# A change to a kernel

A Trainium2 kernel in raw Bass. Each change is traced through the code before it is run; then its result is given, and at the end why.

## The inputs

From the reference program:

~~~python
kernel_name = 'mk_sandwich_d1_jaxref_r4_087db0'
_drawn_inputs = setup_inputs
def setup_inputs(seed: int=0):
    np.random.seed(seed)
    _w = jnp.asarray
    def _L0_attn_setup():
        import jax, jax.numpy as jnp
        import numpy as np
        N_EMBED = 512
        N_HEAD = 16
        HEAD_DIM = N_EMBED // N_HEAD
        def _rotate(x):
            x1, x2 = jnp.split(x, 2, axis=-1)
            return jnp.concatenate((-x2, x1), axis=-1)
        key = jax.random.key(seed)
        k1, k2, k3 = jax.random.split(key, 3)
        B, T = (2, 512)
        x = jax.random.normal(k1, (B, T, N_EMBED), dtype=jnp.float32)
        w_attn = jax.random.normal(k2, ((N_HEAD + 2) * HEAD_DIM, N_EMBED), dtype=jnp.float32) * 0.02
        w_out = jax.random.normal(k3, (N_EMBED, N_EMBED), dtype=jnp.float32) * 0.02
        return {'x': x, 'w_attn': w_attn, 'w_out': w_out}
    _L0_attn_in = _L0_attn_setup()
    def _L0_ffn_setup():
        import jax, jax.numpy as jnp
        import numpy as np
        key = jax.random.key(seed)
        k1, k2, k3, k4 = jax.random.split(key, 4)
        B, S, D_IN, D_OUT = (4, 1024, 512, 512)
        x = jax.random.normal(k1, (B, S, D_IN), dtype=jnp.float32)
        weight = jax.random.normal(k2, (D_OUT, D_IN), dtype=jnp.float32) * 0.02
        scale_weight = jax.random.uniform(k3, (D_OUT,), dtype=jnp.float32, minval=0.5, maxval=1.5)
        bias = jax.random.normal(k4, (D_OUT,), dtype=jnp.float32) * 0.02
        return {'x': x, 'weight': weight, 'scale_weight': scale_weight, 'bias': bias}
    _L0_ffn_in = _L0_ffn_setup()
    _d = {'L0_attn_x': _L0_attn_in['x'], 'L0_attn_w_attn': _L0_attn_in['w_attn'], 'L0_attn_w_out': _L0_attn_in['w_out'], 'L0_ffn_weight': _L0_ffn_in['weight'], 'L0_ffn_scale_weight': _L0_ffn_in['scale_weight'], 'L0_ffn_bias': _L0_ffn_in['bias']}
    _x0 = _d['L0_attn_x']
    _d['L0_attn_x'] = jax.random.normal(jax.random.fold_in(jax.random.key(seed), 1), (1, 2048, 512), dtype=_x0.dtype)
    del _x0
    return _d
def setup_inputs(seed=0):
    import zlib
    import numpy as np
    out = dict(_drawn_inputs(seed))
    spreads = {}
    factors = {}
    for name, (base, spread) in spreads.items():
        noise = np.random.default_rng([zlib.crc32(name.encode()), seed]).standard_normal(out[name].shape)
        drawn = base * np.exp(spread * noise) if base else spread * noise
        out[name] = jnp.asarray(drawn.astype(out[name].dtype))
    for name, factor in factors.items():
        out[name] = (out[name] * factor).astype(out[name].dtype)
    return out
~~~

## The kernel

This version passes the check below. Parts that the changes do not touch are left out, as marked.

~~~python
from contextlib import ExitStack
import concourse.bass as bass
from concourse import mybir
F32 = mybir.dt.float32
F32R = mybir.dt.float32r
ALU = mybir.AluOpType
ACT = mybir.ActivationFunctionType
AX = mybir.AxisListType
P = 128
T = 2048
E = 512
D = 32
H = E // D
QKV = E + 2 * D
KE = E // P
TILES = T // P
QB = 512
NQB = T // QB
UT = QB // P
HG = P // D
NG = NQB * H // HG
KC = T // P
KB = T // QB
QROWS = 3 * D
MROW = QROWS
AROWS = QROWS + 2
SCALE = float(D) ** -0.5
EPS = 1e-5
PV_LAG = 4
PRING = 8
MAXUNITS = HG * UT * KB // 2
MAX_PLAN = [0, 1, 2, 4, 1, 3, 2, 4, 2, 4, 2, 4, 2, 1, 0, 0]
assert sum(MAX_PLAN) == MAXUNITS and len(MAX_PLAN) == KC
TAKE_STEP = PV_LAG
TURN_STEP = KC - 2
FILLS = 3
def build(nc, x, w_qkv_t, w_out_t, w_ffn_t, ffn_scale, ffn_bias, cos, sin, eye, out):
    x_t = x.rearrange("b (t p) e -> p (b t) e", p=P)
    out_t = out.rearrange("b (t p) e -> p (b t) e", p=P)
    with ExitStack() as ctx:
        def sb(name, shape, dt=F32):
            return ctx.enter_context(nc.sbuf_tensor(name, shape, dt))
        def psum(name, shape):
# ... lines 44 to 101 stand in the diff
        den_ps = psum("den_ps", [P, QB])
# ... lines 103 to 117 stand in the diff
        rotated = sem("rotated")
        q_turned = sem("q_turned")
        hi_taken = sem("hi_taken")
        lo_taken = sem("lo_taken")
        q_filled = [[sem(f"q_filled{b}_{h}") for h in range(HG)] for b in range(2)]
# ... lines 123 to 130 left out
        exp_done = sem("exp_done")
        pv_done = sem("pv_done")
        pairs_summed = sem("pairs_summed")
        den_done = sem("den_done")
# ... lines 135 to 164 stand in the diff
        def span(eng, first, last, end, body, start=0):
            first = max(first, start)
            for i in range(start, first):
                body(i)
            if end - last > first:
                with eng.Fori(first, end - last) as i:
                    body(i)
            for i in range(max(first, end - last), end):
# ... lines 173 to 178 stand in the diff
            return not isinstance(tile, int) or 0 <= tile < TILES
        block = ctx.enter_context(nc.Block())
        @block.sync
        def _(sp):
            def load_x(t, u):
                sp.dma_start(x_in[:, u, :], x_t[:, bass.ds(t, 1), :]).then_inc(x_loaded[u], 16)
# ... lines 185 to 191 stand in the diff
                for u in range(4):
# ... lines 193 to 199 stand in the diff
            def fill(g, b):
                for h in range(HG):
                    rows = slice(h * D, (h + 1) * D)
                    for at, part in enumerate((q_hi, q_hi, q_lo)):
                        sp.dma_start(q_op[at * D:(at + 1) * D, b, h, :].bitcast(F32),
                                     part[rows, bass.ds(g, 1), :]).then_inc(q_filled[b][h], 16)
            def fill_max(g, b):
                sp.wait_ge(neg_taken, g + 1)
                sp.dma_start(q_op[MROW:MROW + 2, b, :, :].rearrange("r h (u q) -> r (h u) q", u=UT).bitcast(F32),
                             neg_t[:].bitcast(F32)).then_inc(m_filled, 16)
            sp.wait_ge(hi_taken, 2 * UT)
            sp.wait_ge(lo_taken, 2 * UT)
            fill(0, 0)
            fill_max(0, 0)
            def turn(j):
                for b in range(2):
                    g = 2 * j + b
                    if isinstance(g, int) and g == 0:
                        sp.wait_ge(hi_taken, 2 * TILES)
                        sp.wait_ge(lo_taken, 2 * TILES)
                    if isinstance(g, int) and g + 1 == NG:
                        break
                    wait(sp, qk_done, HG * KC * g)
# ... lines 223 to 254 stand in the diff
                for i in range(KC):
                    n = j * KC + i
                    wait(pool, exp_done, 2 * HG * (n + 1))
                    wait(pool, den_done, n - 1)
# ... lines 259 to 264 stand in the diff
                    s = 4 * j + u
                    if has(s - 1):
                        t, r = s - 1, (u - 1) % 4
                        pool.wait_ge(y_normed, t + 1)
                        pool.wait_ge(xe_loaded[r], 16 * ((j if r < 3 else j - 1) + 1))
                        wait(pool, xl2_ready, t - 3)
                        wait(pool, o_ready, t - 3)
                        nc.gpsimd.tensor_tensor(x1[:, r, :], xe_in[:, r, :], yn[:, (u - 1) % 2, :],
# ... lines 273 to 285 stand in the diff
                    if has(t + 1):
# ... lines 287 to 293 stand in the diff
                                             ACT.Copy).then_inc(v_taken, 1)
                    if has(t - 1):
                        act.wait_ge(q_turned, t)
                        nc.scalar.activation(q_hi[q_part(t - 1, (u - 1) % 4)].bitcast(F32R),
                                             o_ps[:].rearrange("p (q n) -> p q n", q=KE), ACT.Copy).then_inc(hi_taken, 1)
# ... lines 299 to 324 stand in the diff
                    for h in range(HG):
                        act.wait_ge(qk_done, HG * n + h + 1)
                        if h == 0:
                            wait(act, pv_done, n - PRING + 1)
                            wait(act, pairs_summed, j * KC + (i // 2 - PRING // 2 + 1))
                        nc.scalar.activation(probs[:, i % PRING, h * QB:(h + 1) * QB], s_ps[:, h % 2, :],
                                             ACT.Exp, scale=SCALE).then_inc(exp_done, 1)
                    if c == TURN_STEP and not (isinstance(j, int) and 2 * j + b + 1 == NG):
# ... lines 333 to 389 stand in the diff
                            nc.vector.tensor_tensor(
# ... lines 391 to 418 stand in the diff
                    dve.wait_ge(mx_done, n + 1)
                    nc.vector.tensor_reduce(max_part[:, k // 2, k % 2:k % 2 + 1], mx_ps[:, k % 2, :], AX.X,
                                            ALU.max).then_inc(mx_reduced, 1)
            def negate(g):
                n = HG * UT
                dve.wait_ge(mx_reduced, (g + 1) * MAXUNITS)
                wait(dve, neg_turned, g)
                nc.vector.tensor_reduce(neg_max[:], max_part[:], AX.X, ALU.max, negate=True).then_inc(neg_ready, 1)
                dve.wait_ge(neg_ready, g + 1)
                nc.vector.tensor_copy(neg_parts[:, 0:n].bitcast(F32R), neg_max[:]).then_inc(neg_split, 1)
                dve.wait_ge(neg_split, 2 * g + 1)
                nc.vector.tensor_tensor(neg_parts[:, n:2 * n].bitcast(F32R), neg_max[:], neg_parts[:, 0:n],
# ... lines 431 to 443 stand in the diff
                for b in range(2):
                    g = 2 * j + b
                    more = not (isinstance(g, int) and g + 1 == NG)
                    before = not (isinstance(g, int) and g == 0)
                    first = 0
                    for c in range(KC):
# ... lines 450 to 452 left out
                            if MAX_PLAN[c] and first == MAXUNITS:
                                negate(g + 1)
                        if c == TAKE_STEP and before:
# ... lines 456 to 512 stand in the diff
            def turn_tile(dst, src):
# ... lines 514 to 521 stand in the diff
                    if has(t + 1):
                        v = (u + 1) % 4
                        pe.wait_ge(normed, t + 2)
                        wait(pe, xT_ready, t)
                        turn_tile(s_ps[:, v % 2, :], xln[:, v, :]).then_inc(x_turned, 1)
                    if has(t):
# ... lines 528 to 537 stand in the diff
                        pe.wait_ge(rotated, 2 * t)
                        wait(pe, lo_taken, 2 * t - 2)
                        turn_tile(o_ps[:], q_rot[:, v, :])
                        nc.tensor.transpose(den_ps[0:QROWS, 0:P], k3[:, v, :], ident[:]).then_inc(q_turned, 1)
            span(pe, 1, 2, NQB + 1, slots_a, start=-1)
            def max_unit(g, b, k, fills):
                h, u, keys = k // (2 * UT), k // 2 % UT, k % 2 * 2 * QB
                if k % (2 * UT) == 0:
                    pe.wait_ge(q_filled[b][h], 16 * FILLS * fills)
                wait(pe, mx_reduced, g * MAXUNITS + k - 1)
                for half in range(2):
                    mm = nc.tensor.matmul(mx_ps[:, k % 2, half * QB:(half + 1) * QB],
                                          q_op[0:QROWS, b, h, u * P:(u + 1) * P],
                                          k_op[0:QROWS, keys + half * QB:keys + (half + 1) * QB],
                                          start=True, stop=True)
                mm.then_inc(mx_done, 1)
            def turn_max(g):
                pe.wait_ge(neg_split, 2 * (g + 1))
                nc.tensor.transpose(mx_ps[0:2 * HG * UT, 0, 0:P], neg_parts[:], ident[:]).then_inc(neg_turned, 1)
            def scores(n, b, c, h):
                wait(pe, exp_done, HG * n + h - 1)
                nc.tensor.matmul(s_ps[:, h % 2, :], k_op[:, c * P:(c + 1) * P], q_op[:, b, h, :],
                                 start=True, stop=True).then_inc(qk_done, 1)
            def weighted_sum(n, c):
                pe.wait_ge(exp_done, HG * (n + 1))
                for h in range(HG):
                    last = nc.tensor.matmul(o_ps[h * D:(h + 1) * D, :], v_sb[:, c, :],
                                            probs[:, c % PRING, h * QB:(h + 1) * QB],
                                            start=(c == 0), stop=(c == KC - 1))
                last.then_inc(pv_done, 1)
            def total(n, i):
                pe.wait_ge(pairs_summed, n + 1)
                for h in range(HG):
                    last = nc.tensor.matmul(den_ps[h * D:(h + 1) * D, :], ones[:],
                                            pair_sum[:, i % 2, h * QB:(h + 1) * QB],
                                            start=(i == 0), stop=(i == KC // 2 - 1))
                last.then_inc(den_done, 1)
            def lagged(g, c):
                if c == 0:
                    wait(pe, o_taken, g)
                weighted_sum(g * KC + c, c)
            def lagged_total(g, c):
                if c % 2:
                    if c == 1:
                        wait(pe, den_taken, g)
                    total(g * (KC // 2) + c // 2, c // 2)
            pe.wait_ge(const_set, 3)
            pe.wait_ge(lo_taken, 2 * TILES)
            pe.wait_ge(hi_taken, 2 * TILES)
# ... lines 587 to 589 left out
            def turn(j):
                for b in range(2):
# ... lines 592 to 595 left out
                    for c in range(KC):
# ... lines 597 to 602 left out
                        else:
                            late = (g - 1, KC + c - PV_LAG) if not (isinstance(g, int) and g == 0) else None
# ... lines 605 to 607 left out
                        n = g * KC + c
# ... lines 609 to 622 left out
                        unit()
                        assert not units
            span(pe, 1, 1, PAIRS, turn)
# ... lines 626 to 633 stand in the diff
                    if has(s - 3):
                        t = s - 3
                        pe.wait_ge(xl2_ready, t + 1)
# ... lines 637 to 655 stand in the diff
    import numpy as np
    import concourse.bacc as bacc
    from concourse.bass_utils import run_bass_kernel_spmd
    pos = (10000.0 ** ((-2.0 * np.arange(0, D, 2) - 1.0) / D)).astype(np.float32)
# ... lines 660 to 662 left out
    def by_tile(a):
        return np.ascontiguousarray(a.reshape(TILES, P, D).transpose(1, 0, 2))
    arrays = {
        "x": np.ascontiguousarray(inputs["L0_attn_x"]),
        "w_qkv_t": np.ascontiguousarray(np.asarray(inputs["L0_attn_w_attn"]).T),
        "w_out_t": np.ascontiguousarray(np.asarray(inputs["L0_attn_w_out"]).T),
# ... lines 669 to 681 left out
~~~

## The check

Each version is built for the chip and then run in the instruction-level simulator with its race detector on. The run must end, and the outputs must be finite and agree with the reference within bounds. A version can fail by a data race, a semaphore race, a deadlock, NaN or inf, wrong values, a read of memory that it has not written, or a refusal by the build. The simulator fills memory that was never written with NaN and refuses most reads of bytes that still belong to an earlier tile.

## Change 1, to the kernel above

~~~diff
--- before.py
+++ after.py
@@ -44,58 +44,66 @@
             return ctx.enter_context(nc.psum_tensor(name, shape, F32))
         def sem(name):
             return ctx.enter_context(nc.semaphore(name))
-        wout = sb("wout", [P, KE, E])
+        bias_b = sb("bias_b", [P, E])
+        wout_hi = sb("wout_hi", [P, KE, E], F32R)
+        wout_lo = sb("wout_lo", [P, KE, E], F32R)
         wffn = sb("wffn", [P, KE, E])
-        bias_b = sb("bias_b", [P, E])
-        scale_b = sb("scale_b", [P, E])
-        cos_sb = sb("cos_sb", [P, TILES, D])
-        sin_sb = sb("sin_sb", [P, TILES, D])
         ident = sb("ident", [P, P])
         ones = sb("ones", [P, D])
         eps = sb("eps", [P, 1])
         q_hi = sb("q_hi", [P, NG, QB])
         q_lo = sb("q_lo", [P, NG, QB])
-        att = q_hi
+        att_hi, att_lo = q_hi, q_lo
         k_op = sb("k_op", [AROWS, T], F32R)
-        q_op = sb("q_op", [AROWS, 2, HG, QB], F32R)
         v_sb = sb("v_sb", [P, KC, D])
-        probs = sb("probs", [P, PRING, HG * QB])
-        pair_sum = sb("pair_sum", [P, 2, HG * QB])
-        wqkv = pair_sum[:].rearrange("p b n -> p (b n)")[:, 0:KE * QKV].rearrange("p (k n) -> p k n", k=KE)
+        neg_parts = sb("neg_parts", [P, 2 * HG * UT])
+        neg_t = sb("neg_t", [2 * HG * UT, P], F32R)
         max_part = sb("max_part", [P, HG * UT, KB // 2])
         neg_max = sb("neg_max", [P, HG * UT])
-        neg_parts = sb("neg_parts", [P, 2 * HG * UT])
-        neg_t = sb("neg_t", [2 * HG * UT, P], F32R)
         o_sb = sb("o_sb", [P, QB])
         den_sb = sb("den_sb", [P, QB])
         rden = sb("rden", [P, QB])
-        def room(slot, n, size=E):
-            return probs[:, slot, 0:n * size].rearrange("p (n e) -> p n e", n=n)
-        x_in = room(0, 4)
-        xln = room(2, 4)
-        xT = room(3, 2)
-        q_rot = probs[:, 3, 2 * E:4 * E].rearrange("p (n e) -> p n e", n=2)
-        rot_a = room(4, 1, E + D)[:, 0, :]
-        rot_b = probs[:, 4, 1024:1024 + E + D]
-        k3 = probs[:, 5, 0:2 * QROWS].rearrange("p (n e) -> p n e", n=2)
-        xe_in = room(0, 4)
-        x1 = room(1, 4)
-        yn = probs[:, 2, 0:2 * E].rearrange("p (n e) -> p n e", n=2)
-        xl2 = probs[:, 2, 2 * E:4 * E].rearrange("p (n e) -> p n e", n=2)
-        x2T = probs[:, 3, 0:2 * E].rearrange("p (n e) -> p n e", n=2)
-        zb = probs[:, 3, 2 * E:4 * E].rearrange("p (n e) -> p n e", n=2)
-        att_t = room(4, 4)
-        zn = probs[:, 5, 0:2 * E].rearrange("p (n e) -> p n e", n=2)
-        o_t = probs[:, 5, 2 * E:4 * E].rearrange("p (n e) -> p n e", n=2)
-        st_a = sb("st_a", [P, 4, 6])
-        mv_a = sb("mv_a", [P, 4, 2])
-        sd_a = sb("sd_a", [P, 4])
-        rs_a = sb("rs_a", [P, 4])
-        st_e = sb("st_e", [P, 3, 6])
-        mv_e = sb("mv_e", [P, 3, 2, 2])
-        sd_e = sb("sd_e", [P, 3, 2])
-        rs_e = sb("rs_e", [P, 3, 2])
-        nm_e = sb("nm_e", [P, 2])
+        st = sb("st", [P, 4, 4, 6])
+        mv = sb("mv", [P, 4, 4, 2])
+        sd = sb("sd", [P, 4, 4])
+        rs = sb("rs", [P, 4, 4])
+        nm = sb("nm", [P, 4, 4])
+        with ExitStack() as scope:
+            def sc(name, shape, dt=F32):
+                return scope.enter_context(nc.sbuf_tensor(name, shape, dt))
+            wffn_hi = sc("wffn_hi", [P, KE, E], F32R)
+            x2T_hi = sc("x2T_hi", [P, 2, E], F32R)
+            x2T_lo = sc("x2T_lo", [P, 2, E], F32R)
+            att_t = sc("att_t", [P, 4, 2, E], F32R)
+            xe_in = sc("xe_in", [P, 4, E])
+            wffn_lo = sc("wffn_lo", [P, KE, E], F32R)
+            x1 = sc("x1", [P, 4, E])
+            yn = sc("yn", [P, 2, E])
+            xl2 = sc("xl2", [P, 2, E])
+            zb = sc("zb", [P, 2, E])
+            zn = sc("zn", [P, 2, E])
+            o_t = sc("o_t", [P, 4, E])
+        q_op = sb("q_op", [AROWS, 2, HG, QB], F32R)
+        with ExitStack() as scope:
+            def sa(name, shape, dt=F32):
+                return scope.enter_context(nc.sbuf_tensor(name, shape, dt))
+            x_in = sa("x_in", [P, 4, E])
+            xln = sa("xln", [P, 4, E])
+            xT_hi = sa("xT_hi", [P, 2, E], F32R)
+            xT_lo = sa("xT_lo", [P, 2, E], F32R)
+            q_rot = sa("q_rot", [P, 2, E])
+            k3 = sa("k3", [P, 2, QROWS])
+            rot_a = sa("rot_a", [P, 2, E + D])
+            rot_b = sa("rot_b", [P, 2, E + D])
+            wqkv = sa("wqkv", [P, KE, QKV])
+            wqkv_hi = sa("wqkv_hi", [P, KE, QKV], F32R)
+            wqkv_lo = sa("wqkv_lo", [P, KE, QKV], F32R)
+            wout = sa("wout", [P, KE, E])
+            scale_b = sa("scale_b", [P, E])
+            cos_sb = sa("cos_sb", [P, TILES, D])
+            sin_sb = sa("sin_sb", [P, TILES, D])
+        probs = sb("probs", [P, PRING, HG * QB])
+        pair_sum = sb("pair_sum", [P, 2, HG * QB])
         s_ps = psum("s_ps", [P, 2, QB])
         mx_ps = psum("mx_ps", [P, 2, 2 * QB])
         o_ps = psum("o_ps", [P, QB])
@@ -103,15 +111,20 @@
         w_loaded = sem("w_loaded")
         t_loaded = sem("t_loaded")
         e_loaded = sem("e_loaded")
+        wout_loaded = sem("wout_loaded")
         x_loaded = [sem(f"x_loaded{u}") for u in range(4)]
         const_set = sem("const_set")
         scaled = sem("scaled")
+        w_split = sem("w_split")
+        wout_split = sem("wout_split")
         inverse_a = sem("inverse_a")
+        coef_a = sem("coef_a")
         products = sem("products")
         stats_a = sem("stats_a")
         std_a = sem("std_a")
         normed = sem("normed")
         x_turned = sem("x_turned")
+        xT_hi_ready = sem("xT_hi_ready")
         xT_ready = sem("xT_ready")
         qkv_done = sem("qkv_done")
         v_taken = sem("v_taken")
@@ -135,30 +148,27 @@
         o_taken = sem("o_taken")
         den_taken = sem("den_taken")
         den_inv = sem("den_inv")
+        att_whole = sem("att_whole")
         att_ready = sem("att_ready")
         xe_loaded = [sem(f"xe_loaded{i}") for i in range(4)]
         att_loaded = [sem(f"att_loaded{i}") for i in range(4)]
         y_done = sem("y_done")
-        y_stat = sem("y_stat")
-        y_std = sem("y_std")
-        y_inv = sem("y_inv")
-        y_coef = sem("y_coef")
+        stat_e = [sem(f"stat_e{n}") for n in range(3)]
+        std_e = [sem(f"std_e{n}") for n in range(3)]
+        inverse_e = [sem(f"inverse_e{n}") for n in range(3)]
+        coef_e = [sem(f"coef_e{n}") for n in range(3)]
         y_normed = sem("y_normed")
         x1_ready = sem("x1_ready")
-        x1_stat = sem("x1_stat")
-        x1_std = sem("x1_std")
-        x1_coef = sem("x1_coef")
         xl2_ready = sem("xl2_ready")
         x2_turned = sem("x2_turned")
+        x2T_hi_ready = sem("x2T_hi_ready")
         x2T_ready = sem("x2T_ready")
         z_done = sem("z_done")
         z_biased = sem("z_biased")
-        z_stat = sem("z_stat")
-        z_std = sem("z_std")
-        z_coef = sem("z_coef")
         zn_ready = sem("zn_ready")
         o_ready = sem("o_ready")
-        stored = [sem("stored0"), sem("stored1")]
+        wffn_split = sem("wffn_split")
+        stored = [sem(f"stored{i}") for i in range(4)]
         def wait(eng, s, n):
             if not isinstance(n, int) or n > 0:
                 eng.wait_ge(s, n)
@@ -173,6 +183,7 @@
                 body(i)
         PAIRS = NG // 2
         SLOT_CHUNKS = NQB + 1
+        TAIL = PRING // 2
         def q_part(t, u):
             return (slice(None), bass.ds(t - u, HG), slice(u * P, (u + 1) * P))
         def has(tile):
@@ -185,7 +196,7 @@
             for u in range(4):
                 load_x(u, u)
             sp.dma_start(ident[:], eye).then_inc(t_loaded, 16)
-            sp.dma_start(wqkv, w_qkv_t.rearrange("(k p) n -> p k n", p=P)).then_inc(w_loaded, 16)
+            sp.dma_start(wqkv[:], w_qkv_t.rearrange("(k p) n -> p k n", p=P)).then_inc(w_loaded, 16)
             sp.dma_start(cos_sb[:], cos).then_inc(t_loaded, 16)
             sp.dma_start(sin_sb[:], sin).then_inc(t_loaded, 16)
             def reload(j):
@@ -193,7 +204,7 @@
                     sp.wait_ge(normed, 4 * j + u - 3)
                     load_x(4 * j + u, u)
             span(sp, 2, 0, NQB, reload, start=1)
-            sp.dma_start(wout[:], w_out_t.rearrange("(k p) n -> p k n", p=P)).then_inc(e_loaded, 16)
+            sp.dma_start(wout[:], w_out_t.rearrange("(k p) n -> p k n", p=P)).then_inc(wout_loaded, 16)
             sp.dma_start(wffn[:], w_ffn_t.rearrange("(k p) n -> p k n", p=P)).then_inc(e_loaded, 16)
             sp.dma_start(scale_b[:], ffn_scale.partition_broadcast(P)).then_inc(e_loaded, 16)
             sp.dma_start(bias_b[:], ffn_bias.partition_broadcast(P)).then_inc(e_loaded, 16)
@@ -223,32 +234,46 @@
                     fill(g + 1, 1 - b)
                     fill_max(g + 1, 1 - b)
             span(sp, 1, 1, PAIRS, turn)
-            sp.wait_ge(att_ready, NG)
-            sp.wait_ge(pv_done, NG * KC)
-            sp.wait_ge(pairs_summed, NG * KC // 2)
+            sp.wait_ge(pv_done, NG * KC - TAIL)
+            sp.wait_ge(pairs_summed, (NG * KC - TAIL) // 2)
             def slots(j):
                 for u in range(4):
                     s = 4 * j + u
                     if has(s):
+                        if u == 0:
+                            sp.wait_ge(att_ready, 2 * HG * (j + 1))
+                        wait(sp, y_done, s - 3)
+                        for at, part in enumerate((att_hi, att_lo)):
+                            sp.dma_start(att_t[:, u, at, :].rearrange("p (q n) -> p q n", q=KE).bitcast(F32),
+                                         part[:, bass.ds(4 * j, 4), u * P:(u + 1) * P]).then_inc(att_loaded[u], 16)
                         wait(sp, x1_ready, s - 3)
-                        wait(sp, y_done, s - 3)
                         sp.dma_start(xe_in[:, u, :], x_t[:, bass.ds(s, 1), :]).then_inc(xe_loaded[u], 16)
-                        src = att[:, bass.ds(4 * j, 4), u * P:(u + 1) * P]
-                        sp.dma_start(att_t[:, u, :].rearrange("p (q n) -> p q n", q=KE), src).then_inc(att_loaded[u], 16)
-                    if has(s - 4):
-                        sp.wait_ge(o_ready, s - 3)
-                        sp.dma_start(out_t[:, bass.ds(s - 4, 1), :], o_t[:, u % 2, :]).then_inc(stored[u % 2], 16)
-            span(sp, 1, 1, SLOT_CHUNKS, slots)
+                    if has(s - 8):
+                        sp.wait_ge(o_ready, s - 7)
+                        sp.dma_start(out_t[:, bass.ds(s - 8, 1), :], o_t[:, u, :]).then_inc(stored[u], 16)
+            span(sp, 2, 2, SLOT_CHUNKS + 1, slots)
             for s in stored:
-                sp.wait_ge(s, 16 * TILES // 2)
+                sp.wait_ge(s, 16 * TILES // 4)
         @block.gpsimd
         def _(pool):
             nc.gpsimd.memset(ones[:], 1.0).then_inc(const_set, 1)
             nc.gpsimd.memset(eps[:], EPS).then_inc(const_set, 1)
             pool.wait_ge(const_set, 2)
             nc.gpsimd.memset(k_op[MROW:MROW + 2, :].bitcast(F32), 1.0).then_inc(const_set, 1)
-            pool.wait_ge(e_loaded, 64)
-            pool.wait_ge(const_set, 3)
+            def slots_a(j):
+                for u in range(4):
+                    t = 4 * j + u
+                    v = u % 2
+                    pool.wait_ge(products, 3 * t + 3)
+                    wait(pool, q_turned, t - 1)
+                    nc.gpsimd.tensor_tensor(q_rot[:, v, :], rot_a[:, v, 0:E], rot_b[:, v, 0:E],
+                                            ALU.add).then_inc(rotated, 1)
+                    nc.gpsimd.tensor_tensor(k3[:, v, :].rearrange("p (n d) -> p n d", n=3),
+                                            rot_a[:, v, E:E + D].unsqueeze(1).to_broadcast([P, 3, D]),
+                                            rot_b[:, v, E:E + D].unsqueeze(1).to_broadcast([P, 3, D]),
+                                            ALU.add).then_inc(rotated, 1)
+            span(pool, 1, 0, NQB, slots_a)
+            pool.wait_ge(e_loaded, 48)
             for k in range(KE):
                 nc.gpsimd.tensor_tensor(wffn[:, k, :], wffn[:, k, :], scale_b[:], ALU.mult).then_inc(scaled, 1)
             def turn(j):
@@ -259,6 +284,8 @@
                     c = 2 * i % PRING
                     nc.gpsimd.tensor_tensor(pair_sum[:, i % 2, :], probs[:, c, :], probs[:, c + 1, :],
                                             ALU.add).then_inc(pairs_summed, 1)
+            pool.wait_ge(wout_split, 2)
+            pool.wait_ge(q_turned, TILES)
             span(pool, 1, 1, PAIRS, turn)
             def slots(j):
                 for u in range(4):
@@ -273,13 +300,22 @@
                                                 ALU.add).then_inc(x1_ready, 1)
                     if has(s - 4):
                         pool.wait_ge(zn_ready, s - 3)
-                        wait(pool, stored[u % 2], 16 * (2 * j - 2 + u // 2))
-                        nc.gpsimd.tensor_tensor(o_t[:, u % 2, :], x1[:, u, :], zn[:, u % 2, :],
+                        wait(pool, stored[u], 16 * (j - 1))
+                        nc.gpsimd.tensor_tensor(o_t[:, u, :], x1[:, u, :], zn[:, u % 2, :],
                                                 ALU.add).then_inc(o_ready, 1)
             span(pool, 1, 1, SLOT_CHUNKS, slots)
         @block.scalar
         def _(act):
             act.wait_ge(const_set, 3)
+            def split_hi(hi, whole, done):
+                nc.scalar.activation(hi[:], whole[:], ACT.Copy).then_inc(done, 1)
+            def standard(k, slot, stat, done, n):
+                act.wait_ge(stat, n)
+                nc.scalar.activation(sd[:, k, slot:slot + 1], mv[:, k, slot, 1:2], ACT.Sqrt,
+                                     bias=eps[:, 0:1]).then_inc(done, 1)
+            def normed_to(dst, src, k, slot, done):
+                nc.scalar.activation(dst, src, ACT.Identity, bias=nm[:, k, slot:slot + 1],
+                                     scale=rs[:, k, slot:slot + 1]).then_inc(done, 1)
             def slots_a(j):
                 for u in range(4):
                     t = 4 * j + u
@@ -287,7 +323,15 @@
                         v = (u + 1) % 2
                         act.wait_ge(x_turned, t + 2)
                         wait(act, qkv_done, t)
-                        nc.scalar.activation(xT[:, v, :], s_ps[:, v, :], ACT.Copy).then_inc(xT_ready, 1)
+                        nc.scalar.activation(xT_hi[:, v, :], s_ps[:, v, :], ACT.Copy).then_inc(xT_hi_ready, 1)
+                    if has(t + 3):
+                        v = (u + 3) % 4
+                        act.wait_ge(coef_a, t + 4)
+                        wait(act, x_turned, t)
+                        normed_to(xln[:, v, :], x_in[:, v, :], 0, v, normed)
+                    if isinstance(t, int) and t == -1:
+                        act.wait_ge(w_loaded, 16)
+                        split_hi(wqkv_hi, wqkv, w_split)
                     if has(t):
                         act.wait_ge(qkv_done, t + 1)
                         nc.scalar.activation(v_sb[:, bass.ds(t, 1), :], mx_ps[:, u % 2, E + D:QKV].unsqueeze(1),
@@ -299,26 +343,36 @@
                         nc.scalar.activation(k_op[0:QROWS, bass.ds((t - 1) * P, P)],
                                              den_ps[0:QROWS, 0:P], ACT.Copy).then_inc(hi_taken, 1)
                     if has(t + 4):
-                        act.wait_ge(stats_a, t + 5)
-                        nc.scalar.activation(sd_a[:, u:u + 1], mv_a[:, u, 1:2], ACT.Sqrt,
-                                             bias=eps[:, 0:1]).then_inc(std_a, 1)
+                        standard(0, u, stats_a, std_a, t + 5)
             span(act, 1, 2, NQB + 1, slots_a, start=-1)
+            act.wait_ge(wout_loaded, 16)
+            split_hi(wout_hi, wout, wout_split)
             act.wait_ge(lo_taken, 2 * TILES)
             act.wait_ge(q_turned, TILES)
+            act.wait_ge(wout_split, 2)
+            act.wait_ge(scaled, KE)
             def take_max(g):
                 act.wait_ge(neg_turned, g + 1)
                 wait(act, m_filled, 16 * g)
                 nc.scalar.activation(neg_t[:], mx_ps[0:2 * HG * UT, 0, 0:P], ACT.Copy).then_inc(neg_taken, 1)
             def take(g):
                 act.wait_ge(pv_done, (g + 1) * KC)
-                wait(act, att_ready, g)
+                wait(act, att_ready, 2 * g)
                 nc.scalar.activation(o_sb[:], o_ps[:], ACT.Copy).then_inc(o_taken, 1)
                 act.wait_ge(den_done, (g + 1) * KC // 2)
                 nc.scalar.activation(den_sb[:], den_ps[:], ACT.Copy).then_inc(den_taken, 1)
             take_max(0)
+            def round_att(g):
+                act.wait_ge(att_whole, g + 1)
+                nc.scalar.activation(att_hi[:, bass.ds(g, 1), :].bitcast(F32R), o_sb[:].unsqueeze(1),
+                                     ACT.Copy).then_inc(att_ready, 1)
             def turn(j):
                 for i in range(2 * KC):
                     b, c = divmod(i, KC)
+                    if isinstance(j, int) and j == PAIRS - 1 and b == 1 and c == 1:
+                        split_hi(wffn_hi, wffn, wffn_split)
+                    if c == TAKE_STEP + 2 and not (isinstance(j, int) and j == 0 and b == 0):
+                        round_att(2 * j + b - 1)
                     if c == TAKE_STEP and not (isinstance(j, int) and j == 0 and b == 0):
                         take(2 * j + b - 1)
                     n = j * 2 * KC + i
@@ -333,57 +387,73 @@
                         take_max(2 * j + b + 1)
             span(act, 1, 1, PAIRS, turn)
             take(NG - 1)
-            def std(stat, done, k, t, r):
-                act.wait_ge(stat, t + 1)
-                nc.scalar.activation(sd_e[:, k, r:r + 1], mv_e[:, k, r, 1:2], ACT.Sqrt,
-                                     bias=eps[:, 0:1]).then_inc(done, 1)
+            round_att(NG - 1)
             def slots(j):
                 for u in range(4):
                     s = 4 * j + u
                     if has(s - 1):
-                        std(y_stat, y_std, 0, s - 1, (u - 1) % 2)
+                        standard(1, (u - 1) % 4, stat_e[0], std_e[0], s)
                     if has(s - 2):
-                        std(x1_stat, x1_std, 1, s - 2, u % 2)
+                        standard(2, (u - 2) % 4, stat_e[1], std_e[1], s - 1)
                     if has(s - 3):
+                        r = (u - 3) % 2
                         act.wait_ge(x2_turned, s - 2)
                         wait(act, z_done, s - 4)
-                        nc.scalar.activation(x2T[:, (u - 3) % 2, :], s_ps[:, (u - 3) % 2, :],
-                                             ACT.Copy).then_inc(x2T_ready, 1)
+                        nc.scalar.activation(x2T_hi[:, r, :], s_ps[:, r, :], ACT.Copy).then_inc(x2T_hi_ready, 1)
+                    if has(s - 1):
+                        r = (u - 1) % 2
+                        act.wait_ge(coef_e[0], s)
+                        wait(act, x1_ready, s - 2)
+                        normed_to(yn[:, r, :], mx_ps[:, r, 0:E], 1, (u - 1) % 4, y_normed)
+                    if has(s - 2):
+                        act.wait_ge(coef_e[1], s - 1)
+                        wait(act, x2_turned, s - 3)
+                        normed_to(xl2[:, u % 2, :], x1[:, (u - 2) % 4, :], 2, (u - 2) % 4, xl2_ready)
                     if has(s - 4):
-                        std(z_stat, z_std, 2, s - 4, u % 2)
-                    if has(s - 1):
-                        act.wait_ge(y_coef, s)
-                        wait(act, x1_ready, s - 2)
-                        nc.scalar.activation(yn[:, (u - 1) % 2, :], mx_ps[:, (u - 1) % 2, 0:E], ACT.Identity,
-                                             bias=nm_e[:, (u - 1) % 2:(u - 1) % 2 + 1],
-                                             scale=rs_e[:, 0, (u - 1) % 2:(u - 1) % 2 + 1]).then_inc(y_normed, 1)
+                        standard(3, u, stat_e[2], std_e[2], s - 3)
+                        act.wait_ge(coef_e[2], s - 3)
+                        wait(act, o_ready, s - 4)
+                        normed_to(zn[:, u % 2, :], zb[:, u % 2, :], 3, u, zn_ready)
             span(act, 1, 1, SLOT_CHUNKS, slots)
         @block.vector
         def _(dve):
+            def split_lo(lo, whole, hi, done):
+                nc.vector.tensor_tensor(lo, whole, hi.bitcast(F32), ALU.subtract).then_inc(done, 1)
+            def statistics(k, slot, src, stat):
+                nc.vector.bn_stats(st[:, k, slot, :], src)
+                nc.vector.drain()
+                nc.vector.bn_aggr(mv[:, k, slot, :], st[:, k, slot, :]).then_inc(stat, 1)
+            def coefficients(k, slot, std, inverse, coef, n):
+                dve.wait_ge(std, n)
+                nc.vector.reciprocal(rs[:, k, slot:slot + 1], sd[:, k, slot:slot + 1]).then_inc(inverse, 1)
+                dve.wait_ge(inverse, n)
+                nc.vector.tensor_scalar(nm[:, k, slot:slot + 1], mv[:, k, slot, 0:1], rs[:, k, slot:slot + 1], -1.0,
+                                        ALU.mult, ALU.mult).then_inc(coef, 1)
             def slots_a(j):
                 for u in range(4):
                     t = 4 * j + u
                     if has(t + 3):
-                        v = (u + 3) % 4
-                        dve.wait_ge(std_a, t + 4)
-                        nc.vector.reciprocal(rs_a[:, v:v + 1], sd_a[:, v:v + 1]).then_inc(inverse_a, 1)
-                        dve.wait_ge(inverse_a, t + 4)
-                        wait(dve, x_turned, t)
-                        nc.vector.tensor_scalar(xln[:, v, :], x_in[:, v, :], mv_a[:, v, 0:1], rs_a[:, v:v + 1],
-                                                ALU.subtract, ALU.mult).then_inc(normed, 1)
+                        coefficients(0, (u + 3) % 4, std_a, inverse_a, coef_a, t + 4)
+                    if has(t + 1):
+                        v = (u + 1) % 2
+                        dve.wait_ge(xT_hi_ready, t + 2)
+                        split_lo(xT_lo[:, v, :], s_ps[:, v, :], xT_hi[:, v, :], xT_ready)
+                    if isinstance(t, int) and t == -1:
+                        dve.wait_ge(w_split, 1)
+                        split_lo(wqkv_lo[:], wqkv[:], wqkv_hi[:], w_split)
                     if has(t):
-                        n = H + 1
+                        n, v = H + 1, u % 2
                         src = mx_ps[:, u % 2, 0:E + D]
                         halves = src.rearrange("p (h two d) -> p h two d", two=2, d=D // 2)
-                        rb = rot_b.rearrange("p (h two d) -> p h two d", two=2, d=D // 2)
+                        rb = rot_b[:, v, :].rearrange("p (h two d) -> p h two d", two=2, d=D // 2)
                         cs = cos_sb[:, bass.ds(t, 1), :].to_broadcast([P, n, D])
                         sn = sin_sb[:, bass.ds(t, 1), :]
                         if isinstance(t, int) and t == 0:
                             dve.wait_ge(t_loaded, 48)
                         dve.wait_ge(qkv_done, t + 1)
                         dve.wait_ge(v_taken, t + 1)
-                        wait(dve, rotated, 2 * t)
-                        nc.vector.tensor_tensor(rot_a.rearrange("p (h d) -> p h d", d=D),
+                        wait(dve, rotated, 2 * t - 2)
+                        nc.vector.tensor_tensor(rot_a[:, v, :].rearrange("p (h d) -> p h d", d=D),
                                                 src.rearrange("p (h d) -> p h d", d=D), cs,
                                                 ALU.mult).then_inc(products, 1)
                         for half in range(2):
@@ -391,28 +461,20 @@
                                 rb[:, :, half, :], halves[:, :, 1 - half, :],
                                 sn[:, :, half * D // 2:(half + 1) * D // 2].to_broadcast([P, n, D // 2]),
                                 ALU.mult).then_inc(products, 1)
-                        dve.wait_ge(products, 3 * t + 3)
-                        wait(dve, q_turned, t - 1)
-                        nc.vector.tensor_tensor(q_rot[:, u % 2, :], rot_a[:, 0:E], rot_b[:, 0:E],
-                                                ALU.add).then_inc(rotated, 1)
-                        nc.vector.tensor_tensor(k3[:, u % 2, :].rearrange("p (n d) -> p n d", n=3),
-                                                rot_a[:, E:E + D].unsqueeze(1).to_broadcast([P, 3, D]),
-                                                rot_b[:, E:E + D].unsqueeze(1).to_broadcast([P, 3, D]),
-                                                ALU.add).then_inc(rotated, 1)
                     if has(t + 4):
                         dve.wait_ge(x_loaded[u], 16 * (j + 2))
-                        nc.vector.bn_stats(st_a[:, u, :], x_in[:, u, :])
-                        nc.vector.drain()
-                        nc.vector.bn_aggr(mv_a[:, u, :], st_a[:, u, :]).then_inc(stats_a, 1)
+                        wait(dve, coef_a, t + 1)
+                        wait(dve, normed, t + 1)
+                        statistics(0, u, x_in[:, u, :], stats_a)
                     if has(t - 1):
                         dve.wait_ge(hi_taken, 2 * t)
                         at = q_part(t - 1, (u - 1) % 4)
-                        nc.vector.tensor_tensor(q_lo[at].bitcast(F32R), o_ps[:].rearrange("p (q n) -> p q n", q=KE),
-                                                q_hi[at], ALU.subtract).then_inc(lo_taken, 1)
+                        split_lo(q_lo[at].bitcast(F32R), o_ps[:].rearrange("p (q n) -> p q n", q=KE), q_hi[at], lo_taken)
                         kl = k_op[D:2 * D, bass.ds((t - 1) * P, P)]
-                        nc.vector.tensor_tensor(kl, den_ps[D:2 * D, 0:P], kl.bitcast(F32),
-                                                ALU.subtract).then_inc(lo_taken, 1)
+                        split_lo(kl, den_ps[D:2 * D, 0:P], kl, lo_taken)
             span(dve, 1, 2, NQB + 1, slots_a, start=-1)
+            dve.wait_ge(wout_split, 1)
+            split_lo(wout_lo[:], wout[:], wout_hi[:], wout_split)
             def reduce_units(g, first, count):
                 for k in range(first, first + count):
                     n = g * MAXUNITS + k
@@ -431,13 +493,16 @@
                                         ALU.subtract).then_inc(neg_split, 1)
             def invert(g):
                 dve.wait_ge(den_taken, g + 1)
-                wait(dve, att_ready, g)
+                wait(dve, att_whole, g)
                 nc.vector.reciprocal(rden[:], den_sb[:]).then_inc(den_inv, 1)
             def finish(g):
                 dve.wait_ge(den_inv, g + 1)
                 dve.wait_ge(o_taken, g + 1)
-                nc.vector.tensor_tensor(att[:, bass.ds(g, 1), :], o_sb[:].unsqueeze(1), rden[:].unsqueeze(1),
-                                        ALU.mult).then_inc(att_ready, 1)
+                nc.vector.tensor_tensor(o_sb[:], o_sb[:], rden[:], ALU.mult).then_inc(att_whole, 1)
+            def finish_lo(g):
+                dve.wait_ge(att_ready, 2 * g + 1)
+                at = (slice(None), bass.ds(g, 1), slice(None))
+                split_lo(att_lo[at].bitcast(F32R), o_sb[:].unsqueeze(1), att_hi[at], att_ready)
             reduce_units(0, 0, MAXUNITS)
             negate(0)
             def turn(j):
@@ -456,57 +521,41 @@
                             invert(g - 1)
                         if c == TAKE_STEP + 1 and before:
                             finish(g - 1)
+                        if c == TAKE_STEP + 2 and before:
+                            finish_lo(g - 1)
             span(dve, 1, 1, PAIRS, turn)
+            dve.wait_ge(wffn_split, 1)
+            dve.wait_ge(pv_done, NG * KC - TAIL)
+            dve.wait_ge(pairs_summed, (NG * KC - TAIL) // 2)
+            split_lo(wffn_lo[:], wffn[:], wffn_hi[:], wffn_split)
             invert(NG - 1)
             finish(NG - 1)
-            def stats(src, k, r, stat, t):
-                nc.vector.bn_stats(st_e[:, k, :], src)
-                nc.vector.drain()
-                nc.vector.bn_aggr(mv_e[:, k, r, :], st_e[:, k, :]).then_inc(stat, 1)
-            def coef(k, r, done, coefs, t):
-                dve.wait_ge(done, t + 1)
-                nc.vector.reciprocal(rs_e[:, k, r:r + 1], sd_e[:, k, r:r + 1]).then_inc(coefs, 1)
+            finish_lo(NG - 1)
             def slots(j):
                 for u in range(4):
                     s = 4 * j + u
                     if has(s - 1):
-                        t, r = s - 1, (u - 1) % 2
-                        dve.wait_ge(y_done, t + 1)
-                        wait(dve, y_normed, t - 1)
-                        stats(mx_ps[:, r, 0:E], 0, r, y_stat, t)
+                        dve.wait_ge(y_done, s)
+                        statistics(1, (u - 1) % 4, mx_ps[:, (u - 1) % 2, 0:E], stat_e[0])
                     if has(s - 2):
-                        t, r = s - 2, u % 2
-                        dve.wait_ge(x1_ready, t + 1)
-                        wait(dve, xl2_ready, t - 1)
-                        stats(x1[:, (u - 2) % 4, :], 1, r, x1_stat, t)
+                        dve.wait_ge(x1_ready, s - 1)
+                        statistics(2, (u - 2) % 4, x1[:, (u - 2) % 4, :], stat_e[1])
+                    if has(s - 1):
+                        coefficients(1, (u - 1) % 4, std_e[0], inverse_e[0], coef_e[0], s)
+                    if has(s - 2):
+                        coefficients(2, (u - 2) % 4, std_e[1], inverse_e[1], coef_e[1], s - 1)
+                    if has(s - 3):
+                        r = (u - 3) % 2
+                        dve.wait_ge(x2T_hi_ready, s - 2)
+                        split_lo(x2T_lo[:, r, :], s_ps[:, r, :], x2T_hi[:, r, :], x2T_ready)
                     if has(s - 4):
-                        t, r = s - 4, u % 2
-                        dve.wait_ge(z_done, t + 1)
-                        wait(dve, zn_ready, t)
-                        nc.vector.tensor_tensor(zb[:, r, :], mx_ps[:, r, E:2 * E], bias_b[:], ALU.add).then_inc(z_biased, 1)
-                        dve.wait_ge(z_biased, t + 1)
-                        stats(zb[:, r, :], 2, r, z_stat, t)
-                    if has(s - 1):
-                        t, r = s - 1, (u - 1) % 2
-                        dve.wait_ge(y_std, t + 1)
-                        nc.vector.reciprocal(rs_e[:, 0, r:r + 1], sd_e[:, 0, r:r + 1]).then_inc(y_inv, 1)
-                        dve.wait_ge(y_inv, t + 1)
-                        nc.vector.tensor_scalar(nm_e[:, r:r + 1], mv_e[:, 0, r, 0:1], rs_e[:, 0, r:r + 1], -1.0,
-                                                ALU.mult, ALU.mult).then_inc(y_coef, 1)
-                    if has(s - 2):
-                        t, r = s - 2, u % 2
-                        coef(1, r, x1_std, x1_coef, t)
-                        dve.wait_ge(x1_coef, t + 1)
-                        wait(dve, x2_turned, t - 1)
-                        nc.vector.tensor_scalar(xl2[:, r, :], x1[:, (u - 2) % 4, :], mv_e[:, 1, r, 0:1],
-                                                rs_e[:, 1, r:r + 1], ALU.subtract, ALU.mult).then_inc(xl2_ready, 1)
-                    if has(s - 4):
-                        t, r = s - 4, u % 2
-                        coef(2, r, z_std, z_coef, t)
-                        dve.wait_ge(z_coef, t + 1)
-                        wait(dve, o_ready, t)
-                        nc.vector.tensor_scalar(zn[:, r, :], zb[:, r, :], mv_e[:, 2, r, 0:1],
-                                                rs_e[:, 2, r:r + 1], ALU.subtract, ALU.mult).then_inc(zn_ready, 1)
+                        dve.wait_ge(z_done, s - 3)
+                        wait(dve, zn_ready, s - 4)
+                        nc.vector.tensor_tensor(zb[:, u % 2, :], mx_ps[:, u % 2, E:2 * E], bias_b[:],
+                                                ALU.add).then_inc(z_biased, 1)
+                        dve.wait_ge(z_biased, s - 3)
+                        statistics(3, u, zb[:, u % 2, :], stat_e[2])
+                        coefficients(3, u, std_e[2], inverse_e[2], coef_e[2], s - 3)
             span(dve, 1, 1, SLOT_CHUNKS, slots)
         @block.tensor
         def _(pe):
@@ -514,8 +563,15 @@
                 for k in range(KE):
                     last = nc.tensor.transpose(dst[:, k * P:(k + 1) * P], src[:, k * P:(k + 1) * P], ident[:])
                 return last
+            def product(dst, lhs, rhs):
+                for k in range(KE):
+                    for n, (a, b) in enumerate(((0, 0), (0, 1), (1, 0))):
+                        last = nc.tensor.matmul(dst, lhs(a, k), rhs(b, k), start=(k == 0 and n == 0),
+                                                stop=(k == KE - 1 and n == 2))
+                return last
+            def block_k(parts, *at):
+                return lambda part, k: parts[part][(slice(None), *at, slice(k * P, (k + 1) * P))]
             pe.wait_ge(t_loaded, 48)
-            pe.wait_ge(w_loaded, 16)
             def slots_a(j):
                 for u in range(4):
                     t = 4 * j + u
@@ -528,10 +584,11 @@
                         pe.wait_ge(xT_ready, t + 1)
                         wait(pe, rotated, 2 * t - 2)
                         wait(pe, v_taken, t - 1)
+                        if isinstance(t, int) and t == 0:
+                            pe.wait_ge(w_split, 2)
                         for cols in (slice(0, E), slice(E, QKV)):
-                            for k in range(KE):
-                                last = nc.tensor.matmul(mx_ps[:, u % 2, cols], xT[:, u % 2, k * P:(k + 1) * P],
-                                                        wqkv[:, k, cols], start=(k == 0), stop=(k == KE - 1))
+                            last = product(mx_ps[:, u % 2, cols], block_k((xT_hi, xT_lo), u % 2),
+                                           lambda part, k: (wqkv_hi, wqkv_lo)[part][:, k, cols])
                         last.then_inc(qkv_done, 1)
                     if has(t - 1):
                         v = (u - 1) % 2
@@ -626,8 +683,7 @@
             for c in range(KC - PV_LAG, KC):
                 lagged(NG - 1, c)
                 lagged_total(NG - 1, c)
-            pe.wait_ge(scaled, KE)
-            pe.wait_ge(e_loaded, 64)
+            pe.wait_ge(wout_split, 2)
             def slots(j):
                 for u in range(4):
                     s = 4 * j + u
@@ -637,19 +693,20 @@
                         wait(pe, x2T_ready, t - 1)
                         turn_tile(s_ps[:, (u - 3) % 2, :], xl2[:, (u - 3) % 2, :]).then_inc(x2_turned, 1)
                     if has(s):
-                        pe.wait_ge(att_loaded[u], 16 * (j + 1))
+                        pe.wait_ge(att_loaded[u], 32 * (j + 1))
                         wait(pe, y_normed, s - 1)
-                        for k in range(KE):
-                            last = nc.tensor.matmul(mx_ps[:, u % 2, 0:E], att_t[:, u, k * P:(k + 1) * P],
-                                                    wout[:, k, :], start=(k == 0), stop=(k == KE - 1))
+                        last = product(mx_ps[:, u % 2, 0:E],
+                                       lambda part, k: att_t[:, u, part, k * P:(k + 1) * P],
+                                       lambda part, k: (wout_hi, wout_lo)[part][:, k, :])
                         last.then_inc(y_done, 1)
                     if has(s - 3):
                         t, r = s - 3, (u - 3) % 2
                         pe.wait_ge(x2T_ready, t + 1)
                         wait(pe, z_biased, t - 1)
-                        for k in range(KE):
-                            last = nc.tensor.matmul(mx_ps[:, r, E:2 * E], x2T[:, r, k * P:(k + 1) * P],
-                                                    wffn[:, k, :], start=(k == 0), stop=(k == KE - 1))
+                        if isinstance(t, int) and t == 0:
+                            pe.wait_ge(wffn_split, 2)
+                        last = product(mx_ps[:, r, E:2 * E], block_k((x2T_hi, x2T_lo), r),
+                                       lambda part, k: (wffn_hi, wffn_lo)[part][:, k, :])
                         last.then_inc(z_done, 1)
             span(pe, 1, 1, SLOT_CHUNKS, slots)
 def kernel(**inputs):
~~~

### Trace

1. Hunks in order.
   - Allocation: `probs` views become named tensors in two closed scopes; hi/lo weights are added; `wout`, `cos_sb`, `sin_sb` and `scale_b` move into the second scope.
   - Semaphores: split, coefficient and hi-ready ones are added; `stored` grows from 2 to 4.
   - SP: `wout_loaded`; two att loads per slot; starts at `NG * KC - TAIL`; stores lag 8 slots.
   - Pool: takes the rotary adds; `o_t` has 4 slots.
   - Act: hi halves, `xln`, `xl2`, `zn`, `round_att`.
   - DVE: lo halves, coefficients, `finish_lo`.
   - PE: three-term `product` with F32R operands.

2. Space.
   - Persistent tensors before the first scope: bias 2048, three weights 24576, ident/ones/eps 644, q_hi and q_lo 65536, `k_op` 8192, `v_sb` 2048, neg and max 832, o/den/rden 6144, statistics 704. The sum is 110724 bytes, about 110752 with eps padded to 32.
   - Scope one is 81920, reaching 192672. `q_op` adds 16384, giving 127136.
   - Scope two is 80128, reaching 207264. `probs` and `pair_sum` add 65536 + 16384, reaching 209056.
   - About 208 KiB is usable, so about 3,800 bytes remain. PSUM stays at 2+4+1+1 = 8 banks.

3. Aliases by offset.
   - `wffn_hi` is exactly `q_op` b=0; the two `x2T` tensors are b=1.
   - Over `probs`: `att_t` is slots 0–1, `xe_in` 2, `wffn_lo` 3, `x1` 4, `yn`/`xl2` 5, `zb`/`zn` 6, `o_t` 7.
   - Scope two: `x_in` to `wqkv_lo` cover `probs` and the first 256 bytes of `pair_sum`; `wout`, scale, cos and sin lie in `pair_sum`.

4. Does attention overwrite phase A data still in use?
   - Act waits `lo_taken` 32, `q_turned` 16, `wout_split` 2 and `scaled` 4 before any exp. `q_turned` 16 implies every qkv product and rotation.
   - Pool waits `wout_split` 2 and `q_turned` 16 before `pair_sum`. DVE's cos/sin reads precede `products`, then `rotated`, then `q_turned`. The exp wait also covers Pool's own scale reads.

5. Is `wffn_hi` written while `q_op` b=0 is read? The split is at `j == PAIRS - 1 and b == 1 and c == 1`, with j static. Act has by then waited on `qk_done` for group 15, chunk 0, behind all group 14 scores on PE. The Trainium skill's TensorE page says matmuls complete in program order. Max units for group 15 read b=1, and the SP fill breaks at `g + 1 == NG`. No reader of b=0 remains.

6. Early epilogue start. `pv_done` 252 and `pairs_summed` 126 mean chunks 0–11 of group 15 are finished, the last using slots 0–3. Only `att_t`, `xe_in` and `wffn_lo` are written on that basis. `x1` follows `y_normed`, hence `y_done`, hence the last weighted sums. `yn` follows Act's `pv_done` 256 and `den_done` 128, the latter behind Pool's last pair. Slots 4–7 are free when reached.

7. Phase A, first trips.
   - t=-4: DVE statistics of tile 0 (`x_loaded[0]` 16), Act `std_a` 1. t=-3: DVE coefficients reach `coef_a` 1, Act writes `xln[0]`.
   - t=-1: PE turns tile 0, Act makes `xT_hi` 0, DVE waits `xT_hi_ready` 1 and makes lo; the weight split follows, and PE waits `w_split` 2 at t=0.
   - Could the two increments of `w_split` be confused? DVE increments only after Act's first, so the order is fixed.

8. Phase A, middle trip t=6.
   - Act writes `xT_hi` for tile 7 after `qkv_done` 6, freeing tile 5's slot. Act writes `xln` for tile 9 after `x_turned` 6, freeing tile 5's.
   - DVE writes `rot_a[0]` after `rotated` 10, so tiles 0–4 are done, including tile 4 of that slot. Pool writes `q_rot[0]` after `q_turned` 5.
   - Statistics of tile 10 wait `coef_a` 7 and `normed` 7, so slot 2's mv/rs/nm are released.
   - PE overwrites an `s_ps` bank only after `xT_ready`, which now means DVE's read, itself after Act's. No two engines share that bank unordered.
   - SP reloads after `normed`, which follows the statistics.

9. Last trips: with `span(..., start=-1)`, j=-1 and 0 are static, 1–2 looped, 3–4 static; `has` trims tiles past 15. Pool's own span runs j=0 and 1–3. All 16 tiles rotate.

10. Attention output. Take at c=4, DVE `finish` at c=5, `round_att` and `finish_lo` at c=6. Does Act at c=6 block what DVE needs at c=5? DVE's c=5 units come from PE's work; the exact PE placement is left out. `finish` itself needs only Act's take at c=4, and `finish_lo` sits after DVE's own c=6 reductions. No cycle shows. `take(g)` waits `att_ready` 2g, so `o_sb` is not replaced before `finish_lo(g-1)`. `att_ready` alternates Act, DVE, ordered by `att_whole` and `att_ready` waits. `q_hi[g]` was copied to `q_op` before group g's scores, so its reuse is ordered.

11. Epilogue loads. For block j, `2 * HG * (j + 1)` = 8, 16, 24, 32 covers groups 4j to 4j+3. Two DMAs add 32 per trip, matching `32 * (j + 1)`; the next pair to the slot waits `y_done` s-3, so no partial sum of 32 can mix trips.

12. Epilogue, s=9.
    - PE: turn 6 (`xl2_ready` 7, Act's slot 8), y 9, z 6 (`x2T_ready` 7). Act: std 8 and 7, `x2T_hi` 6, yn 8, xl2 7, then zn 5. DVE: stats 8 and 7, both coefficients, lo 6, zb 5. Each wait points to an earlier slot or an item ahead on the other queue, so no loop closes.
    - Are four-deep coefficients released? y: `y_done` 9 rests on PE's `y_normed` wait. x1: tile 7 needs `x1_ready` 8, for which Pool waited `xl2_ready` 4, covering tile 3. z: `zn_ready` 5 covers tile 1.
    - The y and z banks of `mx_ps` are separate halves, each 512 columns.

13. Stores. Pool writes `o_t[u]` for tile s-4 after `stored[u]` reaches `16 * (j - 1)`. SP stores s-8 at slot s, j=0 to 5; Pool needs that store at its own slot s, while SP needs only `x1_ready` s-3. Final count is 4×16 = 64 per semaphore.

14. Operand rules. `split_lo` has one PSUM input at most; Pool's new adds are in SBUF; each product has N of 512 or 64 within a bank, with one start per group. Bias arrival reaches DVE through `e_loaded`, `scaled` and `wffn_split`. The three terms drop only lo×lo, and `nm` = −mean·rs gives the same normalisation.

15. Weighing. The riskiest access is `att_t` and `wffn_lo` landing in `probs` while the last four chunks still run; the waits on `NG * KC - TAIL` close it. The use of addresses from closed scopes and a margin of about 3.8 KB are the residual doubts. A pass is forecast.

Verdict before the run: it passes the check (chance of passing: 83 in 100).

### Result

The version passed the check.

## Why change 1 passed

A near version failed with a data race:

~~~text
RaceCondition: Single-core race (core 0)
WRITE(o_sb) without proper synchronization with prior op READ(o_sb) which is DVE instruction #767, but this WRITE is only synchronized with DVE instructions through #766.
Prior Instruction I-3820 : DVE TensorTensor wait:S[att_ready]>=29 out=[dt.float32r@q_lo_set+7168:[[8192, 128], [1, 512]]] in=[dt.float32@o_sb_set:[[512, 128], [1, 512]], dt.float32@q_hi_set+7168:[[8192, 128], [1, 512]]] op=AluOpType.subtract  update:S[att_ready]++1
[cut]
~~~

From that version to this one:

~~~diff
--- before.py
+++ after.py
@@ -358,5 +358,5 @@
             def take(g):
                 act.wait_ge(pv_done, (g + 1) * KC)
-                wait(act, att_whole, g)
+                wait(act, att_ready, 2 * g)
                 nc.scalar.activation(o_sb[:], o_ps[:], ACT.Copy).then_inc(o_taken, 1)
                 act.wait_ge(den_done, (g + 1) * KC // 2)
~~~

The fragile buffer is `o_sb`. It now has three users per group after `take(g)` fills it: `finish(g)` scales it in place on DVE, `round_att(g)` reads it on Act, and `finish_lo(g)` reads it again on DVE. `take(g)` may refill it only after the last of these.

In this version `take` has `wait(act, att_ready, 2 * g)`. Act's round and DVE's subtract each add one to `att_ready` per group, so 2g means that `finish_lo(g - 1)` has completed.

The near version waited on `att_whole`, which `finish` increments, one DVE operation too early. Its message fits that line: the prior read waits `att_ready` >= 29 = 2·14+1 and writes `q_lo` at 7168 = 14·512, so it is `finish_lo(14)`, DVE #767. The writer was synchronised only through #766, likely `finish(14)`. The writing instruction is cut off; it is likely the `o_sb` copy in `take(15)`.

Group 15 has no later maxima, so no further DVE result reaches Act between the two; in earlier groups later DVE reductions likely hid the gap. That is not run separately.

The rule comes from the message and the code: a refill must be ordered after the last reader, here by a wait on that reader's increment.

On a chip. No chip run of this version is shown, and a pass in the simulator leaves that open.

The trace in hindsight. The forecast was right. Step 10 decided it: "`take(g)` waits `att_ready` 2g, so `o_sb` is not replaced before `finish_lo(g-1)`", which is exactly the edge that the near version lacked.

Step 13 is false in "SP needs only `x1_ready` s-3": the slot also waits `y_done` s-3, `att_ready` at u=0, and `o_ready` s-7 before the store. All of these come from the attention phase or from earlier slots, which do not need that store, so its conclusion holds. The space sum recounts to 209056, leaving about 3,800.

The result settles, for the simulator, the doubts over addresses of closed scopes and the margin. Steps 5 and 10 partly rested on left-out PE lines.

To carry over. When a change adds a later reader to a buffer that is refilled every group, check that the refill is ordered after that reader, here by a wait on that reader's increment, above all in the last group, where other traffic no longer orders the two engines.
